# A change to a kernel

A Trainium2 kernel in raw Bass. Each change is traced through the code before it is run; then its result is given, and at the end why.

## The inputs

The reference program's inputs, by name, type and shape:

~~~text
x: float32 [128, 64, 1024]
itok_B_8_3872: int32 [128]
L0_cond_log_dt: float32 [64]
L0_cond_C: float32 [64, 64, 2]
L0_cond_log_A_real: float32 [64, 64]
L0_cond_A_imag: float32 [64, 64]
L0_cond_D: float32 [64]
L0_ffn_route_w: float32 [8, 1024]
L0_ffn_A: float32 [8, 16, 1024]
L0_ffn_Bw: float32 [8, 1024, 16]
~~~

## The kernel

This version passes the check below. Parts that the changes do not touch are left out, as marked.

~~~python
import concourse.bass as bass
import numpy as np
from concourse import mybir
from contextlib import ExitStack
F32 = mybir.dt.float32
F32R = mybir.dt.float32r
I32 = mybir.dt.int32
ALU = mybir.AluOpType
ACT = mybir.ActivationFunctionType
AX = mybir.AxisListType
P = 128
ROUND = 12582912.0
TURN = 6.283185
def conv_ffn_kernel(nc, x, lens, log_dt, Cw, log_A_real, A_imag, D, route_w, Aw, Bw, out):
    B, H, L = x.shape
    N = A_imag.shape[1]
    E, R, _ = Aw.shape
    ER = E * R
    NB = L // P
    NE = NB // 2
    Q = 2 * P
    NS = NE - 1
    NW = ER + E
    HALF = L // 2
# ... lines 25 to 27 left out
    with ctx:
        def sb(name, shape, dt=F32):
            return ctx.enter_context(nc.sbuf_tensor(name, shape, dt))
        def bank(name):
            return ctx.enter_context(nc.psum_tensor(name, [P, 512], F32))
        def sem(name):
            return ctx.enter_context(nc.semaphore(name))
        ident = sb("ident", [P, P])
        twin = sb("twin", [P, P])
        egrid = sb("egrid", [P, Q])
# ... lines 38 to 55 left out
        V, VH, VL, RHO = range(4)
# ... lines 57 to 61 left out
        RHO_PARTS = [(0, H // 8), (H // 8, 3 * H // 8), (H // 2, H // 2)]
# ... lines 63 to 80 left out
        cprod = sb("cprod", [H, 2, 2, N])
        Craw = sb("Craw", [H, 2, N])
        CA = sb("CA", [H, 2, N])
        warm = sb("warm", [P, 1])
        phase = sb("phase", [H, 2, N])
        rr = sb("rr", [H, 2 * N])
        er = sb("er", [H, 2 * N])
        sine = sb("sine", [H, 2, N])
        sine_half = sb("sine_half", [H, 2, N])
        cm1 = sb("cm1", [H, 2, N])
        xt = [sb(f"xt{s}", [P, L]) for s in range(4)]
        Xhi = [sb(f"Xhi{s}", [P, 2, HALF], F32R) for s in range(2)]
        Xlo = [sb(f"Xlo{s}", [P, 2, HALF], F32R) for s in range(2)]
        xeven = sb("xeven", [P, HALF])
        turns_h = [sb(f"turns_h{s}", [P, Q]) for s in range(2)]
        turns_t = [sb(f"turns_t{s}", [P, Q]) for s in range(2)]
        whole = [sb(f"whole{s}", [P, Q]) for s in range(2)]
        frac1 = [sb(f"frac1_{s}", [P, Q]) for s in range(2)]
        frac2 = sb("frac2", [P, Q])
        fraction = [sb(f"fraction{s}", [P, Q]) for s in range(2)]
        wave = [sb(f"wave_{s}", [P, Q]) for s in range(2)]
        wave1 = sb("wave1", [P, Q])
        Grev = [sb(f"Grev{s}", [P, Q]) for s in range(2)]
        Ghi = [sb(f"Ghi{s}", [P, Q], F32R) for s in range(4)]
        Glo = [sb(f"Glo{s}", [P, Q], F32R) for s in range(4)]
        Mx = [sb(f"Mx{s}", [P, P + 1]) for s in range(2)]
        kcol = [sb(f"kcol{s}", [P, 2]) for s in range(2)]
        Bhi = [sb(f"Bhi{s}", [P, 2, P], F32R) for s in range(2)]
        Blo = [sb(f"Blo{s}", [P, 2, P], F32R) for s in range(2)]
        Traw = [sb(f"Traw{s}", [P, Q]) for s in range(2)]
        Thi = [sb(f"Thi{s}", [P, 2, P], F32R) for s in range(2)]
        Tlo = [sb(f"Tlo{s}", [P, 2, P], F32R) for s in range(2)]
        Sf = [sb(f"Sf{s}", [P, NS * P]) for s in range(2)]
        brought = sb("brought", [P, P])
        Shi = [sb(f"Shi{s}", [P, NS * P], F32R) for s in range(2)]
        Slo = [sb(f"Slo{s}", [P, NS * P], F32R) for s in range(2)]
        Y = sb("Y", [P, 2, NE, P])
        top = sb("top", [P, 1])
        rank = sb("rank", [P, E])
        best = sb("best", [P, 1])
        gate = sb("gate", [P, E])
        wh = sb("wh", [P, ER])
        whi = [sb(f"whi{s}", [P, P], F32R) for s in range(2)]
        wlo = [sb(f"wlo{s}", [P, P], F32R) for s in range(2)]
        ost = [sb(f"ost{s}", [P, L]) for s in range(2)]
        kdram = nc.dram_tensor("kdram", [2, P + Q], F32, kind="Internal").ap()
        psX = [bank("psXe"), bank("psXo")]
        psY = [bank("psYe"), bank("psYo")]
        psS = bank("psS")
        psZ = bank("psZ")
        psO = [bank("psO0"), bank("psO1")]
        psB = psO[0][:, :].rearrange("p (j w) -> p j w", j=2)[:, :, 0:P + 1]
        psWh = psZ[:, 256:256 + P]
        in_logs = sem("in_logs")
        in_par = sem("in_par")
        in_len = sem("in_len")
        in_D = sem("in_D")
        in_rw = sem("in_rw")
        in_A = sem("in_A")
        in_B = sem("in_B")
        pad_done = sem("pad_done")
        consts = sem("consts")
        cols_set = sem("cols_set")
        zero_row = sem("zero_row")
        v_set = sem("v_set")
        phases_done = sem("phases_done")
        sines_done = sem("sines_done")
        pack1_done = sem("pack1_done")
        pack2_done = sem("pack2_done")
        exps_set = sem("exps_set")
        den_set = sem("den_set")
        rden_set = sem("rden_set")
        ca_set = sem("ca_set")
        g_set = sem("g_set")
        tabs_turned = sem("tabs_turned")
        tab_done = sem("tab_done")
        rho_done = sem("rho_done")
        mag_done = sem("mag_done")
        mask_done = sem("mask_done")
        w_turned = sem("w_turned")
        w_done = sem("w_done")
        b_turned = sem("b_turned")
        bhi_set = sem("bhi_set")
        blo_set = sem("blo_set")
        x_in = [sem(f"x_in{s}") for s in range(4)]
        k_out = [sem(f"k_out{s}") for s in range(2)]
        t_in = [sem(f"t_in{s}") for s in range(2)]
        o_out = [sem(f"o_out{s}") for s in range(2)]
        turns_done = sem("turns_done")
        whole_done = sem("whole_done")
        frac1_done = sem("frac1_done")
        frac2_done = sem("frac2_done")
        frac_done = sem("frac_done")
        wave_done = sem("wave_done")
        wave1_done = sem("wave1_done")
        grev_done = sem("grev_done")
        ghi_done = sem("ghi_done")
        glo_done = sem("glo_done")
        mx_done = sem("mx_done")
        b_mm = sem("b_mm")
        kcol_done = sem("kcol_done")
        bhi_done = sem("bhi_done")
        blo_done = sem("blo_done")
        thi_done = sem("thi_done")
        tlo_done = sem("tlo_done")
        xt_done = sem("xt_done")
        xhi_done = sem("xhi_done")
        xeven_done = sem("xeven_done")
        xlo_even = sem("xlo_even")
        xlo_odd = sem("xlo_odd")
        s_mm = sem("s_mm")
        s0_copied = sem("s0_copied")
        brought_done = sem("brought_done")
        s_carried = sem("s_carried")
        shi_done = sem("shi_done")
        slo_done = sem("slo_done")
        y_mm = sem("y_mm")
        y_masked = sem("y_masked")
        z_mm = sem("z_mm")
        top_done = sem("top_done")
        rank_done = sem("rank_done")
        best_done = sem("best_done")
        gate_done = sem("gate_done")
        wh_done = sem("wh_done")
        wh_turned = sem("wh_turned")
        whi_done = sem("whi_done")
        wlo_done = sem("wlo_done")
        up_mm = sem("up_mm")
        added = sem("added")
        block = ctx.enter_context(nc.Block())
        class Head:
            def __init__(self, n):
                self.n = n
                self.half = n // 2
                self.quarter = n // 4
                self.s2 = n % 2
                self.s4 = n % 4
                self.there = 0 <= n < H
        def is_head(h, *numbers):
            return h.n in numbers
        def exponents(eng, start, n):
            heads = slice(start, start + n)
            eng.tensor_tensor(rho16[:, heads, :],
                              tab1[:, RHO, heads].rearrange("p (h a) -> p h a", a=1).to_broadcast([P, n, G16]),
                              grid16[:, :].rearrange("p (a g) -> p a g", a=1).to_broadcast([P, n, G16]),
                              ALU.mult).then_inc(rho_done, 1)
        def need(eng, s, count):
            if count > 0:
                eng.wait_ge(s, count)
        def run_steps(step):
            for i in range(H + 1):
                step(lambda d, i=i: Head(i + d))
        def col(t, h):
            return t[:, h.n:h.n + 1]
        def eo(t, j):
            return t[:, j, :]
        @block.sync
        def _(sp):
            sp.dma_start(logs[:, 0:N], log_A_real).then_inc(in_logs, 16)
            sp.dma_start(A_im[:, :], A_imag).then_inc(in_par, 16)
            sp.dma_start(C_nat[:, :, :], Cw).then_inc(in_par, 16)
            def head_rows(t, h):
                return bass.AP(t.tensor, h.n * L, [[H * L, P], [1, L]])
            def load_x(h):
                need(sp, added, (h.n - 3) * 2)
                sp.dma_start(xt[h.s4][:, :], head_rows(x, h)).then_inc(x_in[h.s4], 16)
            def turn_kernel(h):
                need(sp, thi_done, h.n - 1)
                need(sp, tlo_done, h.n - 1)
                need(sp, kcol_done, h.n * 2 + 2)
                with nc.allow_non_contiguous_dma(reason="a column of numbers"):
                    sp.dma_start(bass.AP(kdram.tensor, h.s2 * (P + Q), [[1, P], [P, 2], [1, 1]]),
                                 kcol[h.s2][:, :].rearrange("p (j a) -> p j a", a=1)).then_inc(k_out[h.s2], 16)
                need(sp, k_out[h.s2], h.half * 16 + 16)
                sp.dma_start(Traw[h.s2][:, :],
                             bass.AP(kdram.tensor, h.s2 * (P + Q), [[1, P], [1, Q]])
                             ).then_inc(t_in[h.s2], 16)
            def store_half(h, j):
                need(sp, added, h.n * 2 + j + 1)
                half = slice(j * 512, (j + 1) * 512)
                sp.dma_start(bass.AP(out.tensor, h.n * L + j * 512, [[H * L, P], [1, 512]]),
                             ost[h.s2][:, half]).then_inc(o_out[h.s2], 16)
            def store(h):
                need(sp, added, h.n * 2 + 2)
                sp.dma_start(head_rows(out, h), ost[h.s2][:, :]).then_inc(o_out[h.s2], 16)
            def step(head):
                if head(2).there:
                    load_x(head(2))
                    turn_kernel(head(2))
                if head(-1).there and not is_head(head(-1), H - 1):
                    store(head(-1))
            load_x(Head(0))
            sp.dma_start(A_nat[:, :], Aw.rearrange("e r d -> (e r) d")).then_inc(in_A, 16)
            sp.dma_start(route_nat[:, :], route_w).then_inc(in_rw, 16)
            sp.wait_ge(zero_row, 2)
            sp.dma_start(Dcol[P - 1:P, :], D.rearrange("(a h) -> a h", a=1)).then_inc(in_D, 16)
            for s in range(2):
                sp.dma_start(kdram[s:s + 1, Q:Q + P], zeros[:, :]).then_inc(pad_done, 16)
            with nc.allow_non_contiguous_dma(reason="expert rows of 16"):
                for e in range(E):
                    sp.dma_start(B_nat[:, :, e * R:(e + 1) * R],
                                 Bw[e].rearrange("(j p) r -> p j r", p=P)).then_inc(in_B, 16)
            sp.dma_start(lens_i[:, :], lens.partition_broadcast(P)).then_inc(in_len, 16)
            load_x(Head(1))
            sp.wait_ge(pad_done, 32)
            for n in range(2):
                turn_kernel(Head(n))
            run_steps(step)
            for j in range(2):
                store_half(Head(H - 1), j)
            for s in range(2):
                sp.wait_ge(o_out[s], 16 * (H // 2 + s))
                sp.wait_ge(k_out[s], 16 * (H // 2))
                sp.wait_ge(t_in[s], 16 * (H // 2))
        @block.gpsimd
        def _(pool):
            pool.memset(zeros[:, :], 0.0).then_inc(zero_row, 1)
            pool.memset(Dcol[:, :], 0.0).then_inc(zero_row, 1)
            pool.memset(ident[:, :], 0.0).then_inc(consts, 1)
            pool.memset(twin[:, :], 0.0).then_inc(consts, 1)
            pool.iota(egrid[:, :], pattern=[[-1, Q]], base=Q - 1, channel_multiplier=0,
                      allow_small_or_imprecise_dtypes=True).then_inc(consts, 1)
            pool.iota(grid16[:, :], pattern=[[-1, G16]], base=G16 - 1, channel_multiplier=0,
                      allow_small_or_imprecise_dtypes=True).then_inc(consts, 1)
            pool.iota(desc[:, :], pattern=[[-1, E]], base=E, channel_multiplier=0,
                      allow_small_or_imprecise_dtypes=True).then_inc(consts, 1)
            pool.iota(posn[:, :], pattern=[[P, NB]], base=0, channel_multiplier=1,
                      allow_small_or_imprecise_dtypes=True).then_inc(consts, 1)
            pool.wait_ge(consts, 6)
            pool.affine_select(out=ident[:, :], in_=ident[:, :], compare_op=ALU.not_equal, fill=1.0,
                               base=0, pattern=[[-1, P]], channel_multiplier=1).then_inc(consts, 1)
            pool.affine_select(out=twin[:, :], in_=twin[:, :], compare_op=ALU.not_equal, fill=1.0,
                               base=N, pattern=[[-1, P]], channel_multiplier=1).then_inc(consts, 1)
            pool.wait_ge(consts, 8)
# ... lines 315 to 321 left out
            def over(t):
                return t.rearrange("h (a n) -> h a n", a=1).to_broadcast([H, 2, N])
            pool.wait_ge(in_par, 32)
            pool.tensor_tensor(sq[:, 1, :], Ai, Ai, ALU.mult).then_inc(g_set, 1)
# ... lines 326 to 340 left out
            def turn_parts(h):
                need(pool, whole_done, h.n + 1)
                need(pool, frac2_done, h.n - 1)
                pool.tensor_tensor(frac1[h.s2][:, :], whole[h.s2][:, :], turns_h[h.s2][:, :],
                                   ALU.subtract).then_inc(frac1_done, 1)
# ... lines 346 to 362 left out
            def g_lo(h):
                need(pool, ghi_done, h.n + 1)
                need(pool, y_mm, (h.n - 3) * 2)
                pool.tensor_tensor(Glo[h.s4][:, :], Grev[h.s2][:, ::-1], Ghi[h.s4][:, :].bitcast(F32),
                                   ALU.subtract).then_inc(glo_done, 1)
            def t_lo(h):
                need(pool, thi_done, h.n + 1)
                need(pool, y_mm, (h.n - 1) * 2)
                pool.tensor_tensor(Tlo[h.s2][:, :, :].rearrange("p a b -> p (a b)"), Traw[h.s2][:, ::-1],
                                   Thi[h.s2][:, :, :].rearrange("p a b -> p (a b)").bitcast(F32),
                                   ALU.subtract).then_inc(tlo_done, 1)
            def x_lo(h):
                need(pool, xeven_done, h.n + 1)
                need(pool, y_mm, (h.n - 1) * 2)
                pool.tensor_tensor(Xlo[h.s2][:, 0, :], xeven[:, :], Xhi[h.s2][:, 0, :].bitcast(F32),
                                   ALU.subtract).then_inc(xlo_even, 1)
            def s_lo(h):
                need(pool, shi_done, h.n + 1)
                need(pool, y_mm, (h.n - 1) * 2)
                pool.tensor_tensor(Slo[h.s2][:, :], Sf[h.s2][:, :], Shi[h.s2][:, :].bitcast(F32),
                                   ALU.subtract).then_inc(slo_done, 1)
            def step(head):
                if head(0).there and not is_head(head(0), 0):
                    s_lo(head(0))
                if head(1).there:
                    x_lo(head(1))
                if head(3).there:
                    g_table(head(3))
                if head(1).there:
                    t_lo(head(1))
                if head(3).there:
                    g_lo(head(3))
                if head(4).there:
                    turn_parts(head(4))
            first = [Head(n) for n in range(4)]
            turn_parts(first[0])
            x_lo(first[0])
# ... lines 400 to 413 left out
        def _(act):
            with nc.allow_non_contiguous_dma(reason="64 numbers"):
                act.dma_start(logs[:, N:N + 1], log_dt.rearrange("(h a) -> h a", a=1)).then_inc(in_logs, 16)
            act.wait_ge(cols_set, 2)
            act.activation(warm[:, :], quarter[:, :], ACT.Sin)
            def turns(h):
                need(act, frac1_done, h.n - 1)
                need(act, whole_done, h.n - 1)
                act.activation(turns_h[h.s2][:, :], egrid[:, :], ACT.Identity,
                               scale=col(tab1[:, VH, :], h), bias=quarter[:, :]).then_inc(turns_done, 1)
                act.activation(turns_t[h.s2][:, :], egrid[:, :], ACT.Identity,
                               scale=col(tab1[:, V, :], h), bias=quarter[:, :]).then_inc(turns_done, 1)
            def sines(h):
                need(act, frac_done, h.n + 1)
                need(act, wave1_done, h.n - 1)
                act.activation(wave[h.s2][:, :], fraction[h.s2][:, :], ACT.Sin, scale=TURN).then_inc(wave_done, 1)
            def g_hi(h):
                need(act, grev_done, h.n + 1)
                need(act, y_mm, (h.n - 3) * 2)
                act.activation(Ghi[h.s4][:, :], Grev[h.s2][:, ::-1], ACT.Copy).then_inc(ghi_done, 1)
            def m_matrix(h):
                need(act, b_mm, h.n - 1)
                for j, table in enumerate((M0, M1)):
                    act.activation(Mx[h.s2][:, j * N:(j + 1) * N], twin[:, j * N:(j + 1) * N], ACT.Copy,
                                   scale=col(tab2[:, table, :], h)).then_inc(mx_done, 1)
                act.activation(Mx[h.s2][:, P:P + 1], col(tab2[:, CK, :], h), ACT.Copy).then_inc(mx_done, 1)
            def b_hi(h):
                need(act, b_mm, h.n + 1)
                need(act, k_out[h.s2], h.half * 16)
                act.activation(kcol[h.s2][:, 0:1], psB[:, 0, P:P + 1], ACT.Copy).then_inc(kcol_done, 1)
                act.activation(kcol[h.s2][:, 1:2], psB[:, 1, P:P + 1], ACT.Identity,
                               bias=Dcol[:, h.n:h.n + 1]).then_inc(kcol_done, 1)
                need(act, s_mm, h.n - 1)
                act.activation(Bhi[h.s2][:, :, :], psB[:, :, 0:P], ACT.Copy).then_inc(bhi_done, 1)
            def t_hi(h):
                need(act, t_in[h.s2], h.half * 16 + 16)
                need(act, y_mm, (h.n - 1) * 2)
                act.activation(Thi[h.s2][:, :, :].rearrange("p a b -> p (a b)"), Traw[h.s2][:, ::-1],
                               ACT.Copy).then_inc(thi_done, 1)
            def x_hi(h, j):
                need(act, xt_done, h.n * 2 + j + 1)
                need(act, y_mm, (h.n - 1) * 2)
                act.activation(eo(Xhi[h.s2], j), psX[j][:, :], ACT.Copy).then_inc(xhi_done, 1)
            def x_even(h):
                need(act, xlo_even, h.n)
                act.activation(xeven[:, :], psX[0][:, :], ACT.Copy).then_inc(xeven_done, 1)
            def first_state(h):
                need(act, s_mm, h.n + 1)
                need(act, shi_done, h.n - 1)
                need(act, slo_done, h.n - 1)
                act.activation(Sf[h.s2][:, 0:P], psS[:, 0:P], ACT.Copy).then_inc(s0_copied, 1)
            def s_hi(h):
                need(act, s_carried, h.n * 2 + 2)
                need(act, y_mm, (h.n - 1) * 2)
                act.activation(Shi[h.s2][:, :], Sf[h.s2][:, :], ACT.Copy).then_inc(shi_done, 1)
            def w_hi(h):
                need(act, wh_turned, h.n + 1)
                need(act, up_mm, (h.n - 1) * 2)
                act.activation(whi[h.s2][:, :], psWh, ACT.Copy).then_inc(whi_done, 1)
            def step(head):
                if head(0).there and not is_head(head(0), 0):
                    first_state(head(0))
                if head(4).there:
                    turns(head(4))
                if head(3).there:
                    m_matrix(head(3))
                if head(1).there and not is_head(head(0), 0):
                    x_hi(head(1), 0)
                    x_hi(head(1), 1)
                if head(0).there and not is_head(head(0), 0):
                    s_hi(head(0))
                if head(1).there and not is_head(head(0), 0):
                    x_even(head(1))
                if head(2).there:
                    b_hi(head(2))
                if head(3).there:
                    sines(head(3))
                if head(1).there:
                    t_hi(head(1))
                if head(-1).there:
                    w_hi(head(-1))
                if head(3).there:
                    g_hi(head(3))
            first = [Head(n) for n in range(4)]
            x_hi(first[0], 0)
            x_hi(first[0], 1)
            x_even(first[0])
            act.wait_ge(tabs_turned, 1)
            act.activation(tab1[:, :, :], psY[0][:, 0:4 * H].rearrange("p (t h) -> p t h", h=H),
                           ACT.Copy).then_inc(tab_done, 1)
            act.wait_ge(phases_done, 1)
            act.activation(sine[:, :, :], phase[:, :, :], ACT.Sin, scale=TURN).then_inc(sines_done, 1)
            act.activation(sine_half[:, :, :], phase[:, :, :], ACT.Sin, scale=TURN / 2).then_inc(sines_done, 1)
            act.wait_ge(consts, 10)
            act.wait_ge(tab_done, 1)
            turns(first[0])
            act.wait_ge(rho_done, 3)
            act.activation(magP[:, :, :], rho16[:, :, :], ACT.Exp, scale=float(G16)).then_inc(mag_done, 1)
            act.activation(magQ[:, :, :], rho16[:, :, :], ACT.Exp).then_inc(mag_done, 1)
            sines(first[0])
            act.wait_ge(tabs_turned, 2)
            act.activation(tab2[:, :, :], psY[1][:, 0:5 * H].rearrange("p (t h) -> p t h", h=H),
                           ACT.Copy).then_inc(tab_done, 1)
            act.wait_ge(tab_done, 2)
            m_matrix(first[0])
            turns(first[1])
            m_matrix(first[1])
            act.wait_ge(in_D, 16)
            b_hi(first[0])
            sines(first[1])
            turns(first[2])
            g_hi(first[0])
            b_hi(first[1])
            g_hi(first[1])
            for j in range(2):
                act.wait_ge(b_turned, j + 1)
                act.activation(Bw_hi[:, j * 512:(j + 1) * 512], psY[j][:, :],
                               ACT.Copy).then_inc(bhi_set, 1)
            t_hi(first[0])
            first_state(first[0])
            sines(first[2])
            m_matrix(first[2])
            x_hi(first[1], 0)
            x_hi(first[1], 1)
            x_even(first[1])
            turns(first[3])
            s_hi(first[0])
            g_hi(first[2])
            run_steps(step)
        @block.vector
        def _(dve):
            count = [0]
            def link(ins, but=0):
                count[0] += 1
                ins.then_inc(v_set, 1)
                dve.wait_ge(v_set, count[0] - but)
            TS, TT, STT = dve.tensor_scalar, dve.tensor_tensor, dve.scalar_tensor_tensor
            LOG2E, LN2_HI, LN2_LO = 1.4426950408889634, 0.693359375, -2.12194440e-4
            TAYLOR = (1 / 720, 1 / 120, 1 / 24, 1 / 6, 0.5, 1.0)
            def horner(p, r, c):
                return STT(p, p, c, r, ALU.add, ALU.mult)
            v, k, r, p, t = (ex[:, j, 0:N + 1] for j in range(5))
            dve.memset(quarter[0:N, :], -0.25).then_inc(cols_set, 1)
            dve.memset(quarter[N:P, :], 0.0).then_inc(cols_set, 1)
            dve.wait_ge(in_logs, 32)
            link(TS(v, logs[:, :], 88.0, -87.0, ALU.min, ALU.max))
            link(TS(k, v, LOG2E, ROUND, ALU.mult, ALU.add))
            link(TS(k, k, ROUND, None, ALU.subtract))
# ... lines 562 to 586 left out
            link(TS(V0, w[:, :], inv, None, ALU.mult), 1)
            link(TS(v, rr[:, :], 88.0, -87.0, ALU.min, ALU.max), 1)
            link(dve.tensor_copy(w12[:, :], w[:, :]), 1)
            link(TS(k, v, LOG2E, ROUND, ALU.mult, ALU.add), 1)
# ... lines 591 to 619 left out
            link(TS(t.bitcast(I32), t.bitcast(I32), 23, None, ALU.logical_shift_left), 1)
            TS(phase[:, :, :], phase[:, :, :], 0.5, -0.5, ALU.min, ALU.max).then_inc(phases_done, 1)
            dve.wait_ge(v_set, count[0])
            link(STT(er[:, :], p, 1.0, t, ALU.add, ALU.mult), 1)
# ... lines 624 to 631 left out
            def over(t):
                return t.rearrange("h (a n) -> h a n", a=1).to_broadcast([H, 2, N])
            def whole_turns(h):
                need(dve, turns_done, h.n * 2 + 2)
                need(dve, frac1_done, h.n - 1)
                dve.tensor_scalar(whole[h.s2][:, :], turns_t[h.s2][:, :], ROUND, ROUND,
                                  ALU.add, ALU.subtract).then_inc(whole_done, 1)
            def fractions(h):
                need(dve, frac1_done, h.n + 1)
                need(dve, frac_done, h.n)
                dve.scalar_tensor_tensor(frac2[:, :], egrid[:, :], col(tab1[:, VL, :], h), frac1[h.s2][:, :],
                                         ALU.mult, ALU.add).then_inc(frac2_done, 1)
            def clamp(h):
                need(dve, frac2_done, h.n + 1)
                need(dve, wave_done, h.n - 1)
                dve.tensor_scalar(fraction[h.s2][:, :], frac2[:, :], -0.5, 0.5,
                                  ALU.max, ALU.min).then_inc(frac_done, 1)
            def x_lo(h):
                need(dve, xhi_done, h.n * 2 + 2)
                need(dve, y_mm, (h.n - 1) * 2)
                dve.tensor_tensor(eo(Xlo[h.s2], 1), psX[1][:, :], eo(Xhi[h.s2], 1).bitcast(F32),
                                  ALU.subtract).then_inc(xlo_odd, 1)
            def largest(h):
                need(dve, z_mm, h.n + 1)
                need(dve, gate_done, h.n)
                dve.reduce_max(top[:, :], psZ[:, 0:E], axis=AX.X).then_inc(top_done, 1)
            def first_largest(h):
                need(dve, top_done, h.n + 1)
                dve.scalar_tensor_tensor(rank[:, :], psZ[:, 0:E], top[:, :], desc[:, :],
                                         ALU.is_equal, ALU.mult).then_inc(rank_done, 1)
            def first_best(h):
                need(dve, rank_done, h.n + 1)
                dve.reduce_max(best[:, :], rank[:, :], axis=AX.X).then_inc(best_done, 1)
            def gates(h):
                need(dve, best_done, h.n + 1)
                need(dve, wh_done, h.n)
                dve.tensor_scalar(gate[:, :], rank[:, :], best[:, :], top[:, :],
                                  ALU.is_equal, ALU.mult).then_inc(gate_done, 1)
            def gated(h):
                need(dve, gate_done, h.n + 1)
                need(dve, wh_turned, h.n)
                dve.tensor_tensor(wh[:, :].rearrange("p (e r) -> p e r", r=R),
                                  psZ[:, E:NW].rearrange("p (e r) -> p e r", r=R),
                                  gate[:, :].rearrange("p (e a) -> p e a", a=1)
                                  .to_broadcast([P, E, R]), ALU.mult).then_inc(wh_done, 1)
            def carry(h):
                need(dve, s0_copied, h.n + 1)
                for j in range(NS - 1):
                    need(dve, s_carried, h.n * 2 + j)
                    old, new = slice(j * P, (j + 1) * P), slice((j + 1) * P, (j + 2) * P)
                    for to, fr in ((slice(0, N), slice(N, P)), (slice(N, P), slice(0, N))):
                        dve.scalar_tensor_tensor(brought[to, :], Sf[h.s2][fr, old],
                                                 tab2[fr, BR, h.n:h.n + 1], psS[to, new],
                                                 ALU.mult, ALU.add).then_inc(brought_done, 1)
                    need(dve, brought_done, h.n * 4 + j * 2 + 2)
                    dve.scalar_tensor_tensor(Sf[h.s2][:, new], Sf[h.s2][:, old], col(tab2[:, LR, :], h),
                                             brought[:, :], ALU.mult, ALU.add).then_inc(s_carried, 1)
            def b_lo(h):
                need(dve, bhi_done, h.n + 1)
                need(dve, s_mm, h.n - 1)
                dve.tensor_tensor(Blo[h.s2][:, :, :], psB[:, :, 0:P], Bhi[h.s2][:, :, :].bitcast(F32),
                                  ALU.subtract).then_inc(blo_done, 1)
            def w_lo(h):
                need(dve, whi_done, h.n + 1)
                need(dve, up_mm, (h.n - 1) * 2)
                dve.tensor_tensor(wlo[h.s2][:, :], psWh, whi[h.s2][:, :].bitcast(F32),
                                  ALU.subtract).then_inc(wlo_done, 1)
            def cut(h, j):
                need(dve, y_mm, h.n * 2 + j + 1)
                need(dve, z_mm, h.n)
                dve.tensor_tensor(Y[:, j, :, :].rearrange("p a b -> p (a b)"), psY[j][:, :],
                                  mask[:, j, :, :].rearrange("p a b -> p (a b)"),
                                  ALU.mult).then_inc(y_masked, 1)
            def add(h, j):
                need(dve, up_mm, h.n * 2 + j + 1)
                need(dve, x_in[h.s4], h.quarter * 16 + 16)
                need(dve, o_out[h.s2], h.half * 16)
                half = slice(j * 512, (j + 1) * 512)
                dve.tensor_tensor(ost[h.s2][:, half], psO[j][:, :], xt[h.s4][:, half],
                                  ALU.add).then_inc(added, 1)
            def step(head):
                if head(0).there:
                    carry(head(0))
                if is_head(head(0), 0):
                    whole_turns(head(3))
                    x_lo(head(1))
                if head(-1).there:
                    largest(head(-1))
                if head(3).there:
                    fractions(head(3))
                if head(-1).there:
                    first_largest(head(-1))
                if head(3).there:
                    clamp(head(3))
                if head(-1).there:
                    first_best(head(-1))
                    gates(head(-1))
                    gated(head(-1))
                if head(1).there and not is_head(head(0), 0):
                    x_lo(head(1))
                if head(2).there:
                    b_lo(head(2))
                if head(-1).there:
                    w_lo(head(-1))
                if head(4).there:
                    whole_turns(head(4))
                if head(0).there:
                    cut(head(0), 0)
                    cut(head(0), 1)
                if head(-1).there:
                    add(head(-1), 0)
                    add(head(-1), 1)
            first = [Head(n) for n in range(4)]
            dve.wait_ge(v_set, count[0])
            dve.wait_ge(sines_done, 2)
# ... lines 747 to 773 left out
            dve.wait_ge(w_turned, 1)
            dve.tensor_copy(Wt[:, 0:4, E:NW], psZ[:, :].rearrange("p (c w) -> p c w", w=P)).then_inc(w_done, 1)
            dve.tensor_copy(Wt[:, 4:8, E:NW], psO[1][:, :].rearrange("p (c w) -> p c w", w=P)).then_inc(w_done, 1)
            dve.tensor_copy(Wt[:, :, 0:E], psS[:, 0:NB * E].rearrange("p (c w) -> p c w", w=E)).then_inc(w_done, 1)
# ... lines 778 to 781 left out
            for c in range(NB):
                TS(mask[:, c % 2, c // 2, :], lens_f[:, :], posn[:, c:c + 1], None,
                   ALU.is_gt).then_inc(mask_done, 1)
            b_lo(first[1])
            fractions(first[2])
            clamp(first[2])
            for j in range(2):
                dve.wait_ge(bhi_set, j + 1)
                TT(Bw_lo[:, j * 512:(j + 1) * 512], psY[j][:, :],
                   Bw_hi[:, j * 512:(j + 1) * 512].bitcast(F32), ALU.subtract).then_inc(blo_set, 1)
            dve.wait_ge(mask_done, NB)
            dve.wait_ge(tab_done, 2)
            run_steps(step)
        @block.tensor
        def _(pe):
            def three(dst, pairs, first, last):
                n = 3 * len(pairs)
                i = 0
                for (ah, al), (bh, bl) in pairs:
                    for a, b in ((ah, bh), (ah, bl), (al, bh)):
                        mm = pe.matmul(dst, a, b, start=first and i == 0, stop=last and i == n - 1,
                                       skip_group_check=True)
                        i += 1
                return mm
            def turn_x(h, j):
                need(pe, x_in[h.s4], h.quarter * 16 + 16)
                need(pe, *((xlo_odd, h.n) if j else (xeven_done, h.n)))
                for c in range(NE):
                    at = (2 * c + j) * P
                    last = pe.transpose(psX[j][:, c * P:(c + 1) * P], xt[h.s4][:, at:at + P], ident[:, :])
                last.then_inc(xt_done, 1)
            def project(h, j):
                need(pe, y_masked, h.n * 2 + j + 1)
                if j == 0:
                    need(pe, wlo_done, h.n)
                for c in range(NE):
                    last = pe.matmul(psZ[:, 0:NW], Y[:, j, c, :], Wt[:, 2 * c + j, :],
                                     start=(j == 0 and c == 0), stop=(j == 1 and c == NE - 1),
                                     skip_group_check=True)
                if j == 1:
                    last.then_inc(z_mm, 1)
            def bring(h):
                need(pe, xhi_done, h.n * 2 + 2)
                need(pe, xlo_even, h.n + 1)
                need(pe, xlo_odd, h.n + 1)
                need(pe, bhi_done, h.n + 1)
                need(pe, blo_done, h.n + 1)
                need(pe, s_carried, h.n * 2)
                w = NS * P
                three(psS[:, 0:w],
                      [((Bhi[h.s2][:, j, :], Blo[h.s2][:, j, :]), (Xhi[h.s2][:, j, 0:w], Xlo[h.s2][:, j, 0:w]))
                       for j in range(2)], True, True).then_inc(s_mm, 1)
            def inputs(h):
                need(pe, added, (h.n - 3) * 2 - 1)
                need(pe, blo_done, h.n)
                need(pe, mx_done, h.n * 3 + 3)
                need(pe, grev_done, h.n + 1)
                for j in range(2):
                    last = pe.matmul(psB[:, j, :], Grev[h.s2][:, j * P:(j + 1) * P],
                                     Mx[h.s2][:, :], start=True, stop=True, skip_group_check=True)
                last.then_inc(b_mm, 1)
            def within(h, j):
                need(pe, thi_done, h.n + 1)
                need(pe, tlo_done, h.n + 1)
                T = [(Thi[h.s2][:, j, :], Tlo[h.s2][:, j, :]) for j in range(2)]
                X = [(Xhi[h.s2][:, j, :], Xlo[h.s2][:, j, :]) for j in range(2)]
                if is_head(h, 0):
                    pe.wait_ge(blo_set, j + 1)
                need(pe, y_masked, h.n * 2 - 1 + j)
                three(psY[j][:, :], [(T[0], X[j])] + [(T[1], X[0])] * j, True, False)
            def from_states(h):
                need(pe, shi_done, h.n + 1)
                need(pe, slo_done, h.n + 1)
                need(pe, glo_done, h.n + 1)
                for j in range(2):
                    G = tuple(g[h.s4][:, j * P:(j + 1) * P] for g in (Ghi, Glo))
                    three(psY[j][:, P:512], [(G, (Shi[h.s2][:, :], Slo[h.s2][:, :]))],
                          False, True).then_inc(y_mm, 1)
            def turn_wh(h):
                need(pe, wh_done, h.n + 1)
                need(pe, wlo_done, h.n)
                pe.transpose(psWh, wh[:, :], ident[:, :]).then_inc(wh_turned, 1)
            def up(h, ahead):
                need(pe, whi_done, h.n + 1)
                need(pe, wlo_done, h.n + 1)
                if ahead.there:
                    need(pe, blo_done, ahead.n + 1)
                for j in range(2):
                    need(pe, added, h.n * 2 - 1 + j)
                    half = slice(j * 512, (j + 1) * 512)
                    three(psO[j][:, :], [((whi[h.s2][:, :], wlo[h.s2][:, :]),
                                          (Bw_hi[:, half], Bw_lo[:, half]))],
                          True, True).then_inc(up_mm, 1)
            def step(head):
                if head(0).there:
                    bring(head(0))
                if head(-1).there:
                    project(head(-1), 0)
                    project(head(-1), 1)
                if head(1).there:
                    turn_x(head(1), 0)
                    turn_x(head(1), 1)
                if head(2).there and not is_head(head(0), 0):
                    inputs(head(2))
                if head(0).there:
                    within(head(0), 0)
                    within(head(0), 1)
                if is_head(head(0), 0):
                    inputs(head(2))
                if head(-1).there:
                    turn_wh(head(-1))
                if head(0).there:
                    from_states(head(0))
                if head(-1).there:
                    up(head(-1), head(2))
            def turn_tables(pack, bank_, n):
                for t in range(n):
                    last = pe.transpose(bank_[:, t * H:(t + 1) * H],
                                        pack[:, t, :, :].rearrange("h a n -> h (a n)"), ident[0:H, 0:H])
                last.then_inc(tabs_turned, 1)
            first = [Head(n) for n in range(2)]
            pe.wait_ge(consts, 10)
            turn_x(first[0], 0)
            turn_x(first[0], 1)
            pe.wait_ge(pack1_done, 1)
            turn_tables(pack1, psY[0], 4)
            pe.wait_ge(in_A, 16)
            pe.wait_ge(in_rw, 16)
            for c in range(NB):
                cols = slice((c % 4) * P, (c % 4 + 1) * P)
                pe.transpose((psO[1] if c // 4 else psZ)[:, cols], A_nat[:, c * P:(c + 1) * P], ident[:, :])
            for c in range(NB):
                last = pe.transpose(psS[:, c * E:(c + 1) * E], route_nat[:, c * P:(c + 1) * P],
                                    ident[0:E, 0:E])
            last.then_inc(w_turned, 1)
            pe.wait_ge(pack2_done, 2)
            turn_tables(pack2, psY[1], 5)
            inputs(first[0])
            pe.wait_ge(in_B, 16 * E)
            for c in range(NB):
                cols = slice((c % 4) * P, (c % 4 + 1) * P)
                if c % 4 == 0:
                    pe.wait_ge(tab_done, c // 4 + 1)
                last = pe.transpose(psY[c // 4][:, cols], B_nat[:, c, :], ident[:, :])
                if c % 4 == 3:
                    last.then_inc(b_turned, 1)
            inputs(first[1])
            pe.wait_ge(w_done, 3)
            run_steps(step)
_INS = ['x', 'itok_B_8_3872', 'L0_cond_log_dt', 'L0_cond_C', 'L0_cond_log_A_real', 'L0_cond_A_imag',
        'L0_cond_D', 'L0_ffn_route_w', 'L0_ffn_A', 'L0_ffn_Bw']
def kernel(**inputs):
    import numpy as _np
    import concourse.bacc as _bacc
    from concourse import mybir as _mybir
    from concourse.bass_utils import run_bass_kernel_spmd as _run
    nc = _bacc.Bacc("TRN2", target_bir_lowering=False, num_devices=1)
    arrays, args = {}, []
    for name in _INS:
        a = _np.ascontiguousarray(inputs[name])
        arrays[f"in_{name}_dram"] = a
        args.append(nc.dram_tensor(f"in_{name}_dram", a.shape, _mybir.dt.from_np(a.dtype), kind="ExternalInput").ap())
    shape = inputs['x'].shape
    args.append(nc.dram_tensor("out_0_dram", shape, _mybir.dt.float32, kind="ExternalOutput").ap())
    conv_ffn_kernel(nc, *args)
    r = _run(nc, [arrays], core_ids=[0])
    return r.results[0]["out_0_dram"]
~~~

## The check

Each version is built for the chip and then run in the instruction-level simulator with its race detector on. The run must end, and the outputs must be finite and agree with the reference within bounds. A version can fail by a data race, a semaphore race, a deadlock, NaN or inf, wrong values, a read of memory that it has not written, or a refusal by the build. The simulator fills memory that was never written with NaN and refuses most reads of bytes that still belong to an earlier tile.

## Change 1, to the kernel above

~~~diff
--- before.py
+++ after.py
@@ -105,6 +105,7 @@
         Glo = [sb(f"Glo{s}", [P, Q], F32R) for s in range(4)]
         Mx = [sb(f"Mx{s}", [P, P + 1]) for s in range(2)]
         kcol = [sb(f"kcol{s}", [P, 2]) for s in range(2)]
+        krow = [sb(f"krow{s}", [2, P]) for s in range(2)]
         Bhi = [sb(f"Bhi{s}", [P, 2, P], F32R) for s in range(2)]
         Blo = [sb(f"Blo{s}", [P, 2, P], F32R) for s in range(2)]
         Traw = [sb(f"Traw{s}", [P, Q]) for s in range(2)]
@@ -131,6 +132,8 @@
         psO = [bank("psO0"), bank("psO1")]
         psB = psO[0][:, :].rearrange("p (j w) -> p j w", j=2)[:, :, 0:P + 1]
         psWh = psZ[:, 256:256 + P]
+        def psK(h):
+            return psX[h.n][0:2, 0:P] if h.n < 2 else psZ[0:2, 384:384 + P]
         in_logs = sem("in_logs")
         in_par = sem("in_par")
         in_len = sem("in_len")
@@ -179,6 +182,8 @@
         mx_done = sem("mx_done")
         b_mm = sem("b_mm")
         kcol_done = sem("kcol_done")
+        k_turned = sem("k_turned")
+        krow_done = sem("krow_done")
         bhi_done = sem("bhi_done")
         blo_done = sem("blo_done")
         thi_done = sem("thi_done")
@@ -244,13 +249,14 @@
             def load_x(h):
                 need(sp, added, (h.n - 3) * 2)
                 sp.dma_start(xt[h.s4][:, :], head_rows(x, h)).then_inc(x_in[h.s4], 16)
-            def turn_kernel(h):
+            def write_kernel(h):
+                need(sp, krow_done, h.n + 1)
+                need(sp, t_in[h.s2], h.half * 16)
+                sp.dma_start(bass.AP(kdram.tensor, h.s2 * (P + Q), [[P, 2], [1, P]]),
+                             krow[h.s2][:, :]).then_inc(k_out[h.s2], 16)
+            def skew_kernel(h):
                 need(sp, thi_done, h.n - 1)
                 need(sp, tlo_done, h.n - 1)
-                need(sp, kcol_done, h.n * 2 + 2)
-                with nc.allow_non_contiguous_dma(reason="a column of numbers"):
-                    sp.dma_start(bass.AP(kdram.tensor, h.s2 * (P + Q), [[1, P], [P, 2], [1, 1]]),
-                                 kcol[h.s2][:, :].rearrange("p (j a) -> p j a", a=1)).then_inc(k_out[h.s2], 16)
                 need(sp, k_out[h.s2], h.half * 16 + 16)
                 sp.dma_start(Traw[h.s2][:, :],
                              bass.AP(kdram.tensor, h.s2 * (P + Q), [[1, P], [1, Q]])
@@ -266,7 +272,8 @@
             def step(head):
                 if head(2).there:
                     load_x(head(2))
-                    turn_kernel(head(2))
+                    write_kernel(head(2))
+                    skew_kernel(head(2))
                 if head(-1).there and not is_head(head(-1), H - 1):
                     store(head(-1))
             load_x(Head(0))
@@ -284,7 +291,8 @@
             load_x(Head(1))
             sp.wait_ge(pad_done, 32)
             for n in range(2):
-                turn_kernel(Head(n))
+                write_kernel(Head(n))
+                skew_kernel(Head(n))
             run_steps(step)
             for j in range(2):
                 store_half(Head(H - 1), j)
@@ -439,12 +447,16 @@
                 act.activation(Mx[h.s2][:, P:P + 1], col(tab2[:, CK, :], h), ACT.Copy).then_inc(mx_done, 1)
             def b_hi(h):
                 need(act, b_mm, h.n + 1)
-                need(act, k_out[h.s2], h.half * 16)
+                need(act, k_turned, h.n - 1)
                 act.activation(kcol[h.s2][:, 0:1], psB[:, 0, P:P + 1], ACT.Copy).then_inc(kcol_done, 1)
                 act.activation(kcol[h.s2][:, 1:2], psB[:, 1, P:P + 1], ACT.Identity,
                                bias=Dcol[:, h.n:h.n + 1]).then_inc(kcol_done, 1)
                 need(act, s_mm, h.n - 1)
                 act.activation(Bhi[h.s2][:, :, :], psB[:, :, 0:P], ACT.Copy).then_inc(bhi_done, 1)
+            def k_row(h):
+                need(act, k_turned, h.n + 1)
+                need(act, k_out[h.s2], h.half * 16)
+                act.activation(krow[h.s2][:, :], psK(h), ACT.Copy).then_inc(krow_done, 1)
             def t_hi(h):
                 need(act, t_in[h.s2], h.half * 16 + 16)
                 need(act, y_mm, (h.n - 1) * 2)
@@ -488,6 +500,8 @@
                     b_hi(head(2))
                 if head(3).there:
                     sines(head(3))
+                if head(2).there:
+                    k_row(head(2))
                 if head(1).there:
                     t_hi(head(1))
                 if head(-1).there:
@@ -520,10 +534,12 @@
             m_matrix(first[1])
             act.wait_ge(in_D, 16)
             b_hi(first[0])
+            k_row(first[0])
             sines(first[1])
             turns(first[2])
             g_hi(first[0])
             b_hi(first[1])
+            k_row(first[1])
             g_hi(first[1])
             for j in range(2):
                 act.wait_ge(b_turned, j + 1)
@@ -806,6 +822,8 @@
             def turn_x(h, j):
                 need(pe, x_in[h.s4], h.quarter * 16 + 16)
                 need(pe, *((xlo_odd, h.n) if j else (xeven_done, h.n)))
+                if is_head(h, 1):
+                    pe.wait_ge(krow_done, j + 1)
                 for c in range(NE):
                     at = (2 * c + j) * P
                     last = pe.transpose(psX[j][:, c * P:(c + 1) * P], xt[h.s4][:, at:at + P], ident[:, :])
@@ -840,6 +858,14 @@
                     last = pe.matmul(psB[:, j, :], Grev[h.s2][:, j * P:(j + 1) * P],
                                      Mx[h.s2][:, :], start=True, stop=True, skip_group_check=True)
                 last.then_inc(b_mm, 1)
+            def turn_k(h):
+                need(pe, kcol_done, h.n * 2 + 2)
+                need(pe, krow_done, h.n)
+                if h.n < 2:
+                    need(pe, *((xlo_odd, 1) if h.n else (xeven_done, 1)))
+                need(pe, wh_done, h.n - 2)
+                need(pe, wlo_done, h.n - 3)
+                pe.transpose(psK(h), kcol[h.s2][:, :], ident[:, :]).then_inc(k_turned, 1)
             def within(h, j):
                 need(pe, thi_done, h.n + 1)
                 need(pe, tlo_done, h.n + 1)
@@ -888,6 +914,8 @@
                     within(head(0), 1)
                 if is_head(head(0), 0):
                     inputs(head(2))
+                if head(2).there:
+                    turn_k(head(2))
                 if head(-1).there:
                     turn_wh(head(-1))
                 if head(0).there:
@@ -917,6 +945,7 @@
             pe.wait_ge(pack2_done, 2)
             turn_tables(pack2, psY[1], 5)
             inputs(first[0])
+            turn_k(first[0])
             pe.wait_ge(in_B, 16 * E)
             for c in range(NB):
                 cols = slice((c % 4) * P, (c % 4 + 1) * P)
@@ -926,6 +955,7 @@
                 if c % 4 == 3:
                     last.then_inc(b_turned, 1)
             inputs(first[1])
+            turn_k(first[1])
             pe.wait_ge(w_done, 3)
             run_steps(step)
 _INS = ['x', 'itok_B_8_3872', 'L0_cond_log_dt', 'L0_cond_C', 'L0_cond_log_A_real', 'L0_cond_A_imag',
~~~

### Trace

1. The diff, hunk by hunk.
- New SBUF `krow[s]`, [2, P] fp32, two slots.
- New view `psK(h)`: `psX[h.n][0:2, 0:P]` for heads 0 and 1, `psZ[0:2, 384:512]` for later heads.
- New semaphores `k_turned`, `krow_done`.
- SP: `turn_kernel` splits into `write_kernel` (krow to kdram; waits `krow_done`, `t_in`) and `skew_kernel` (kdram to Traw). The SP wait on `kcol_done` goes. The step and prologue call both.
- ACT `b_hi`: the `k_out` wait becomes `k_turned >= h.n - 1`.
- ACT new `k_row`: psK to krow, placed after `sines(head(3))` in the step and after each `b_hi` in the prologue.
- PE `turn_x`: head 1 waits `krow_done >= j + 1`.
- PE new `turn_k`: transpose of `kcol` into psK, placed before `turn_wh(head(-1))` in the step and after each `inputs` in the prologue.

2. Layout and legality. The old DMA put `kcol[p, j]` at offset p + j·128. The new pattern `[[P, 2], [1, P]]` puts `krow[j, p]` at j·128 + p, and `krow[j, p] = kcol[p, j]` after the transpose, so kdram receives the same bytes. The transpose takes [128, 2] fp32 with the 128×128 `ident` and writes [2, 128] from partition 0, inside one bank: columns 384..511 are bytes 1536..2047. ACT may read PSUM, and the DMA source is SBUF. `krow` adds 2 × 512 B per partition.

3. Slot reuse.
- `kcol[s2]`: its reader is now `turn_k`. `b_hi(n)` waits `k_turned >= n - 1`, meaning `turn_k(n-2)` is complete (n = 2 needs 1, i.e. `turn_k(0)`).
- `krow[s2]`: `k_row(n)` waits `k_out[s2] >= half*16`. For n = 2 that is 16, head 0's write; for n = 5 it is 32, heads 1 and 3.
- kdram slot: `write_kernel(n)` waits `t_in[s2] >= half*16`, the previous skew read of that slot. `skew_kernel` waits `half*16 + 16` for this head's write.
- psK columns: `need(pe, krow_done, h.n)` holds `turn_k(n)` until `k_row(n-1)` has read them.

4. Prologue, bank psX[0]. `turn_k(0)` waits `kcol_done >= 2` and `xeven_done >= 1`. ACT reads psX[0] in `x_hi(0,0)` and `x_even(0)`, both queued ahead of `b_hi(0)`. `turn_x(1, 0)` waits `krow_done >= 1`, so `k_row(0)` has read before the overwrite. `x_hi(1, 0)` waits `xt_done >= 3`.

5. Prologue, bank psX[1]. `turn_k(1)` waits `xlo_odd >= 1`, the DVE read in `x_lo(0)`, which itself needs `xhi_done >= 2`. `turn_x(1, 1)` waits `krow_done >= 2`. The DVE call `x_lo(first[0])` is not among the printed lines; it must lie in the left-out DVE prologue, and its position is not guessed at.

6. Can the prologue cycle? PE: `inputs(0)`, `turn_k(0)`, B transposes, `inputs(1)`, `turn_k(1)`. ACT: `b_hi(0)`, `k_row(0)`, `sines(1)`, ..., `b_hi(1)`, `k_row(1)`. `inputs(1)` needs `grev_done >= 2` after `sines(1)`, which is behind `k_row(0)`, which needs only `turn_k(0)`, earlier on PE. The B transposes wait `in_B`, issued by SP ahead of `write_kernel(0)`. The printed lines give no cycle. `g_table` is partly left out.

7. Steady state, PE write into psZ at step i (n = i + 2). Users of psZ: `project(i-1)` writes columns 0..NW; DVE `largest`, `first_largest`, `gated(i-1)` read them; `turn_wh(i-1)` writes 256..383; `w_hi` and `w_lo(i-1)` read those. `turn_k` waits `wh_done >= n - 2 = i`, so `gated(i-1)` is complete, and it chains back through gate, best, rank and top. It waits `wlo_done >= n - 3 = i - 1`, so `w_lo(i-2)` and `w_hi(i-2)` are complete. At i = 0 both counts are not positive, and the `Wt` copy out of psZ is covered by `pe.wait_ge(w_done, 3)`. The transpose itself meets no reader. Its `first_mm` clearing comes after `project` has closed its group.

8. The ACT read of psZ. `k_row(i+2)` reads `psZ[0:2, 384:512]`, quadrant 0. It starts on `k_turned >= i + 3`. The next PE instruction after `turn_k(i+2)` is `turn_wh(i-1)`: `pe.transpose(psWh, wh[:, :], ident[:, :])`, writing psZ columns 256..383 on all 128 partitions, quadrant 0 included. Is that write held until `k_row` ends? Its waits are `need(pe, wh_done, h.n + 1)` = i and `need(pe, wlo_done, h.n)` = i − 1. These are the same two counts that `turn_k` has just passed, so it issues at once. No `krow_done` wait is there.

9. Is `k_row` held until `turn_wh` ends? Its waits are `k_turned` and `k_out`. The ACT wait on `wh_turned >= i` is in `w_hi(i-1)`, which comes later in the ACT step, after `k_row` and `t_hi`. Earlier ACT waits in the step (`s_mm`, `xt_done`, `b_mm`, `y_mm` for older heads) concern PE work ahead of `turn_k`. So the two accesses are unordered.

10. With numbers. Step 0: `head(-1)` is absent, so there is no `turn_wh`. `project(0, 0)` at step 1 is behind `bring(1)`, which needs `xhi_done >= 4`, set in the ACT prologue; `k_row(2)` is in ACT step 0. `project(0,0)` waits `y_masked >= 1` and `wlo_done >= 0`. `cut(0,0)` follows DVE waits `bhi_done >= 3`, `turns_done >= 10` and `y_mm >= 1`; the first two come from ACT lines ahead of `k_row(2)`, the last from PE needing `shi_done >= 1`, in the prologue. So `project(0,0)` writing psZ is already unordered against `k_row(2)` reading it. Step 1: `turn_k(3)` raises `k_turned` to 4, and `turn_wh(0)` and `k_row(3)` are both free. The same holds at a middle step such as i = 10, and at the last, i = H − 3. From step 2, `project(i-1, 0)` waits `wlo_done >= i - 1`, which follows `w_hi(i-2)` and so `k_row(i+1)`.

11. Do disjoint columns save it? The Trainium skill, "PSUM — Partial Sum Buffer", states that two engines on one bank and quadrant collide whether they touch the same bytes or disjoint columns, and that guarding must be by bank, not address. Partitions 0..1 share quadrant 0 with the full-height writes. This is a PE write against an ACT read in the same bank with nothing ordering them.

12. Remaining places. `w_lo(i-1)` on DVE waits `whi_done`, after `k_row` on ACT. Deadlock in the step: `turn_k(i+2)` needs `b_hi(i+2)`, which needs `inputs(i+2)`, earlier on PE, and `gated(i-1)`, which needs `project(i-1)`, earlier, and `wh_turned >= i - 1`, from the previous step. `from_states(i)` needs `s_hi(i)`, ahead of `b_hi` on ACT. SP `store(i-1)` now sits behind `k_row(i+2)`, which does not depend on it. The closing `k_out` and `t_in` counts are unchanged at one increment of 16 per head.

13. Weighing. Values, slots and legality close on printed lines, and the printed lines give no cycle. The open item is bank psZ: `k_row` reads it with no order against `project(0,0)` once and against `turn_wh(i-1)` on every step from 1 to H − 3. The missing order holds on every schedule, and the timing puts `turn_wh` right beside the read. The forecast is a PSUM bank conflict, reported as a data race.

Verdict before the run: it fails with a data race (chance of passing: 17 in 100).

### Result

The version failed with a data race.

~~~text
PsumBankConflict: PSUM bank conflict (core 0): PE WRITE(psZ) and the earlier Activation READ(psZ) both use PSUM bank 5, partitions 0-31, and nothing orders them: the earlier instruction is Activation instruction #60 and engine PE is only synchronized with Activation instructions through #58.
Prior Instruction I-2375 : ACT Activation wait:S[k_out0]>=16 out=[dt.float32@krow0_set:[[128, 2], [1, 128]]] in=[dt.float32@psZ_set+384:[[512, 2], [1, 128]], 0, 1, 0] func=ActivationFunctionType.Copy  update:S[krow_done]++1
Current Instruction I-8958 :  PE Matmult wait:S[y_masked]>=1 out=[dt.float32@psZ_set:[[512, 128], [1, 136]]] in=[dt.float32@Wt_set:[[1088, 128], [1, 136]], dt.float32@Y_set:[[1024, 128], [1, 128]]] start_tensor_calc=True stop_tensor_calc=False tile_size=(128, 128) tile_position=(0, 0) 
~~~

## Trying a fix

Step 10 found this pair: Activation #60, with `k_out0` >= 16 and output `krow0`, is `k_row(2)`; PE's write after `y_masked` >= 1 is `project(0, 0)`. One wait after the step's `turn_k` must cover both this write and step 8's `turn_wh`.

~~~diff
--- before.py
+++ after.py
@@ -917,4 +917,5 @@
                 if head(2).there:
                     turn_k(head(2))
+                    need(pe, krow_done, head(2).n + 1)
                 if head(-1).there:
                     turn_wh(head(-1))
~~~

PE now passes `turn_k(i+2)` only after `k_row(i+2)` has read `psZ`, so `turn_wh(i-1)` and every later `project` are ordered. The risk is a cycle: `k_row(i+2)` needs `sines(i+3)` and `b_hi(i+2)`, whose PE inputs come earlier in the step, and `y_mm` only from older heads. DVE reaches `clamp(i+3)` without this step's `turn_wh` or `from_states`. Left-out Pool lines, or another hidden conflict, remain a small doubt. Chance of passing: 88 in 100.

The patched version passed the check.

The run confirms that one `krow_done` wait orders both accesses the trace named; it did not show the `turn_wh` conflict alone, and it was not run on a chip. The patch cures the fault. It gives up the overlap of `turn_wh(i-1)` with `k_row(i+2)`, and, since PE issues in order, also that of `from_states(i)`, from step 0 on, which writes `psY` and did not itself need the wait. The printed lines show no other place to mend.

## Why change 1 failed

The rule comes from the Trainium skill, "PSUM — Partial Sum Buffer": two engines must not use one bank × quadrant at once, even on disjoint columns. In the original kernel ACT read `psZ` only in `w_hi`, after `wh_turned`, and `wlo_done` held PE's next write there. By that page, an overlap on a chip raises `PSUM_COLLISION` and can give the reader wrong data; the actual timing on a chip was not run.

The trace in hindsight. The forecast was right. Step 10 decided it, with the rule from step 11, and its counts (3, 10, 1) hold. Step 13 named both pairs but stressed `turn_wh`, which begins at loop step 1 after `project(0, 0)`; the repair closes that pair too. Step 5 rested on the left-out `x_lo(first[0])`, and step 6 on the partly left-out `g_table`. The patched version changes neither prologue order and ran to the end, which settles the doubt about a prologue cycle in the simulator.

To carry over. When a change places a new PSUM view in spare columns of a bank already in use, order its reader against every other engine's access to that bank × quadrant, before and after. Check the first trip separately, where a wait count of zero drops out.
